# Overlapping the end of cross-attention with the start of the quantised feed-forward block, across the PE, ACT and DVE queues

A Trainium2 kernel in raw Bass, reviewed for correctness before it was run.

## The reference

~~~python
import numpy as np
import jax
import jax.numpy as jnp
def _softmax(x, axis=-1):
    return jax.nn.softmax(x, axis=axis)
def _gelu(x):
    return jax.nn.gelu(x, approximate=True)
def _silu(x):
    return jax.nn.silu(x)
def _sigmoid(x):
    return jax.nn.sigmoid(x)
def _layernorm(x, axis=-1, eps=1e-05):
    m = jnp.mean(x, axis=axis, keepdims=True)
    v = jnp.var(x, axis=axis, keepdims=True)
    return (x - m) / jnp.sqrt(v + eps)
def _scatter_add(tgt, idx, src, axis=0):
    return tgt.at[idx].add(src)
def _segment_sum(src, seg, n):
    return jax.ops.segment_sum(src, seg, n)
kernel_name = 'mk_decoder_postln_d1_seqx_r8_f1da6e'
def setup_inputs(seed: int=0):
    np.random.seed(seed)
    _w = jnp.asarray
    def _rec_inputs():
        import jax
        import jax.numpy as jnp
        _rk = jax.random.key(seed)
        x = -0.0002928 + 1 * jax.random.normal(jax.random.fold_in(_rk, 1), (16, 128, 128), jnp.float32)
        _lenS = 128 - jax.random.randint(jax.random.fold_in(_rk, 7), (16,), 0, max(1, 128 // 4) + 1, jnp.int32)
        _lenS2 = 128 - jax.random.randint(jax.random.fold_in(_rk, 8), (16,), 0, max(1, 128 // 4) + 1, jnp.int32)
        _ctx_1024P = jax.random.normal(jax.random.fold_in(_rk, 11), (16, 16, 128), jnp.float32)
        _ctx_1024c = jax.random.dirichlet(jax.random.fold_in(_rk, 511), 0.3 * jnp.ones((16,), jnp.float32), (16, 128))
        _ctx_1024t = jnp.einsum('bsk,bkd->bsd', _ctx_1024c, _ctx_1024P)
        _ctx_1024t = _ctx_1024t * jax.lax.rsqrt(jnp.mean(jnp.square(_ctx_1024t)) + 1e-12) * 0.953939
        ctx_1024 = -1.39393e-06 + 0.999914 * (_ctx_1024t + 0.3 * jax.random.normal(jax.random.fold_in(_rk, 611), (16, 128, 128), jnp.float32))
        _validS = jnp.arange(128)[None, :] < _lenS[:, None]
        _validS2 = jnp.arange(128)[None, :] < _lenS2[:, None]
        _causal = jnp.tril(jnp.ones((128, 128), dtype=bool))
        mask_BxS_bf1 = jnp.ones((16, 128), dtype=bool)
        return (x, ctx_1024, mask_BxS_bf1)
    x, ctx_1024, mask_BxS_bf1 = _rec_inputs()
    def _L0_attn_setup():
        import jax, jax.numpy as jnp
        import numpy as np
        BSZ, T, DM, N = (8, 512, 128, 64)
        LN_EPS = 1e-05
        key = jax.random.key(seed)
        ks = jax.random.split(key, 7)
        return {'x': jax.random.normal(ks[0], (BSZ, T, DM), jnp.float32), 'log_A': jax.random.normal(ks[1], (DM, N), jnp.float32) * 0.01 - 4.0, 'B_param': jax.random.normal(ks[2], (DM, N), jnp.float32) * 0.01, 'C_param': jax.random.normal(ks[3], (DM, N), jnp.float32) * 0.01, 'D_param': jnp.ones((DM,), jnp.float32), 'log_dt': jax.random.normal(ks[4], (DM,), jnp.float32) * 0.01 - 4.0, 'ln_gamma': jnp.ones((DM,), jnp.float32), 'ln_beta': jnp.zeros((DM,), jnp.float32), 'W_out': jax.random.normal(ks[5], (DM, DM), jnp.float32) / np.sqrt(DM).astype(np.float32), 'b_out': jnp.zeros((DM,), jnp.float32)}
    _L0_attn_all = _L0_attn_setup()
    _L0_attn_in = {k: v for k, v in _L0_attn_all.items() if k in ('log_A', 'B_param', 'C_param', 'D_param', 'log_dt', 'ln_gamma', 'ln_beta', 'W_out', 'b_out')}
    del _L0_attn_all
    def _L0_xattn_setup():
        import jax, jax.numpy as jnp
        import numpy as np
        NUM_HEADS = 16
        TOKEN_DIM = 128
        D_HEAD = TOKEN_DIM // NUM_HEADS
        def masked_softmax(scores, mask):
            scores = jnp.clip(scores, -50.0, 50.0)
            exp_scores = jnp.exp(scores)
            if mask is not None:
                exp_scores = jnp.where(mask, exp_scores, 0.0)
            denom = jnp.sum(exp_scores, axis=-1, keepdims=True)
            denom = jnp.where(denom <= 0.0, 1.0, denom)
            return exp_scores / denom
        key = jax.random.key(seed)
        ks = jax.random.split(key, 8)
        B, Sq, Sk = (2, 256, 256)
        scale = 1.0 / np.sqrt(TOKEN_DIM)
        return {'Q': jax.random.normal(ks[0], (B, Sq, TOKEN_DIM), dtype=jnp.float32), 'K': jax.random.normal(ks[1], (B, Sk, TOKEN_DIM), dtype=jnp.float32), 'V': jax.random.normal(ks[2], (B, Sk, TOKEN_DIM), dtype=jnp.float32), 'mask': jnp.ones((B, Sq), dtype=bool), 'W_q': jax.random.normal(ks[3], (TOKEN_DIM, TOKEN_DIM), dtype=jnp.float32) * scale, 'W_k': jax.random.normal(ks[4], (TOKEN_DIM, TOKEN_DIM), dtype=jnp.float32) * scale, 'W_v': jax.random.normal(ks[5], (TOKEN_DIM, TOKEN_DIM), dtype=jnp.float32) * scale, 'W_o': jax.random.normal(ks[6], (TOKEN_DIM, TOKEN_DIM), dtype=jnp.float32) * scale}
    _L0_xattn_all = _L0_xattn_setup()
    _L0_xattn_in = {k: v for k, v in _L0_xattn_all.items() if k in ('W_q', 'W_k', 'W_v', 'W_o')}
    del _L0_xattn_all
    def _L0_ffn_setup():
        import jax, jax.numpy as jnp
        import numpy as np
        HIDDEN = 128
        INNER = 512
        def _weight_quant(w):
            scale = 1.0 / jnp.clip(jnp.mean(jnp.abs(w)), 1e-05)
            wq = jnp.clip(jnp.round(w * scale), -1.0, 1.0) / scale
            return w + jax.lax.stop_gradient(wq - w)
        def _act_quant(x):
            scale = 127.0 / jnp.clip(jnp.max(jnp.abs(x), axis=-1, keepdims=True), 1e-05)
            xq = jnp.clip(jnp.round(x * scale), -128.0, 127.0) / scale
            return x + jax.lax.stop_gradient(xq - x)
        def _bitlinear(x, w):
            return jnp.einsum('bsi,oi->bso', _act_quant(x), _weight_quant(w))
        key = jax.random.key(seed)
        k0, k1, k2, k3 = jax.random.split(key, 4)
        x = jax.random.normal(k0, (4, 256, HIDDEN), dtype=jnp.float32)
        w_gate = jax.random.normal(k1, (INNER, HIDDEN), dtype=jnp.float32) / np.sqrt(HIDDEN)
        w_up = jax.random.normal(k2, (INNER, HIDDEN), dtype=jnp.float32) / np.sqrt(HIDDEN)
        w_down = jax.random.normal(k3, (HIDDEN, INNER), dtype=jnp.float32) / np.sqrt(INNER)
        return {'x': x, 'w_gate': w_gate, 'w_up': w_up, 'w_down': w_down}
    _L0_ffn_all = _L0_ffn_setup()
    _L0_ffn_in = {k: v for k, v in _L0_ffn_all.items() if k in ('w_gate', 'w_up', 'w_down')}
    del _L0_ffn_all
    return {'x': x, 'ctx_1024': ctx_1024, 'mask_BxS_bf1': mask_BxS_bf1, 'L0_attn_log_A': _L0_attn_in['log_A'], 'L0_attn_B_param': _L0_attn_in['B_param'], 'L0_attn_C_param': _L0_attn_in['C_param'], 'L0_attn_D_param': _L0_attn_in['D_param'], 'L0_attn_log_dt': _L0_attn_in['log_dt'], 'L0_attn_ln_gamma': _L0_attn_in['ln_gamma'], 'L0_attn_ln_beta': _L0_attn_in['ln_beta'], 'L0_attn_W_out': _L0_attn_in['W_out'], 'L0_attn_b_out': _L0_attn_in['b_out'], 'L0_xattn_W_q': _L0_xattn_in['W_q'], 'L0_xattn_W_k': _L0_xattn_in['W_k'], 'L0_xattn_W_v': _L0_xattn_in['W_v'], 'L0_xattn_W_o': _L0_xattn_in['W_o'], 'L0_ffn_w_gate': _L0_ffn_in['w_gate'], 'L0_ffn_w_up': _L0_ffn_in['w_up'], 'L0_ffn_w_down': _L0_ffn_in['w_down']}
def reference(x, ctx_1024, mask_BxS_bf1, L0_attn_log_A, L0_attn_B_param, L0_attn_C_param, L0_attn_D_param, L0_attn_log_dt, L0_attn_ln_gamma, L0_attn_ln_beta, L0_attn_W_out, L0_attn_b_out, L0_xattn_W_q, L0_xattn_W_k, L0_xattn_W_v, L0_xattn_W_o, L0_ffn_w_gate, L0_ffn_w_up, L0_ffn_w_down):
    import jax
    import jax.numpy as jnp
    def _L0_attn_ref(x, log_A, B_param, C_param, D_param, log_dt, ln_gamma, ln_beta, W_out, b_out):
        import jax, jax.numpy as jnp
        import numpy as np
        BSZ, T, DM, N = (8, 512, 128, 64)
        LN_EPS = 1e-05
        residual = x
        mu = jnp.mean(x, axis=-1, keepdims=True)
        var = jnp.mean(jnp.square(x - mu), axis=-1, keepdims=True)
        xn = (x - mu) / jnp.sqrt(var + LN_EPS) * ln_gamma + ln_beta
        dt = jnp.exp(log_dt)
        dA = jnp.exp(-jnp.exp(log_A) * dt[:, None])
        dB = B_param * dt[:, None]
        def step(h, u):
            h = dA * h + dB * u[..., None]
            y = jnp.einsum('dn,bdn->bd', C_param, h) + D_param * u
            return (h, y)
        h0 = jnp.zeros((x.shape[0], x.shape[2], dA.shape[1]), x.dtype)
        _, ys = jax.lax.scan(step, h0, jnp.swapaxes(xn, 0, 1))
        y = jnp.swapaxes(ys, 0, 1)
        y = jnp.einsum('btd,ed->bte', y, W_out) + b_out
        return residual + y
    def _L0_xattn_ref(Q, K, V, mask, W_q, W_k, W_v, W_o):
        import jax, jax.numpy as jnp
        import numpy as np
        NUM_HEADS = 16
        TOKEN_DIM = 128
        D_HEAD = TOKEN_DIM // NUM_HEADS
        def masked_softmax(scores, mask):
            scores = jnp.clip(scores, -50.0, 50.0)
            exp_scores = jnp.exp(scores)
            if mask is not None:
                exp_scores = jnp.where(mask, exp_scores, 0.0)
            denom = jnp.sum(exp_scores, axis=-1, keepdims=True)
            denom = jnp.where(denom <= 0.0, 1.0, denom)
            return exp_scores / denom
        B = Q.shape[0]
        q = (Q @ W_q.T).reshape(B, -1, NUM_HEADS, D_HEAD).transpose(0, 2, 1, 3)
        k = (K @ W_k.T).reshape(B, -1, NUM_HEADS, D_HEAD).transpose(0, 2, 1, 3)
        v = (V @ W_v.T).reshape(B, -1, NUM_HEADS, D_HEAD).transpose(0, 2, 1, 3)
        scores = jnp.einsum('bhqd,bhkd->bhqk', q, k) / np.sqrt(D_HEAD)
        m = mask[:, None, :, None] if mask is not None else None
        attn = masked_softmax(scores, m)
        out = jnp.einsum('bhqk,bhkd->bhqd', attn, v)
        out = out.transpose(0, 2, 1, 3).reshape(B, -1, NUM_HEADS * D_HEAD)
        return out @ W_o.T
    def _L0_ffn_ref(x, w_gate, w_up, w_down):
        import jax, jax.numpy as jnp
        import numpy as np
        HIDDEN = 128
        INNER = 512
        def _weight_quant(w):
            scale = 1.0 / jnp.clip(jnp.mean(jnp.abs(w)), 1e-05)
            wq = jnp.clip(jnp.round(w * scale), -1.0, 1.0) / scale
            return w + jax.lax.stop_gradient(wq - w)
        def _act_quant(x):
            scale = 127.0 / jnp.clip(jnp.max(jnp.abs(x), axis=-1, keepdims=True), 1e-05)
            xq = jnp.clip(jnp.round(x * scale), -128.0, 127.0) / scale
            return x + jax.lax.stop_gradient(xq - x)
        def _bitlinear(x, w):
            return jnp.einsum('bsi,oi->bso', _act_quant(x), _weight_quant(w))
        gate = jax.nn.silu(_bitlinear(x, w_gate))
        up = _bitlinear(x, w_up)
        return _bitlinear(gate * up, w_down)
    x = _layernorm(x + _L0_attn_ref(x, L0_attn_log_A, L0_attn_B_param, L0_attn_C_param, L0_attn_D_param, L0_attn_log_dt, L0_attn_ln_gamma, L0_attn_ln_beta, L0_attn_W_out, L0_attn_b_out), axis=-1)
    x = _layernorm(x + _L0_xattn_ref(x, ctx_1024, ctx_1024, mask_BxS_bf1, L0_xattn_W_q, L0_xattn_W_k, L0_xattn_W_v, L0_xattn_W_o), axis=-1)
    x = _layernorm(x + _L0_ffn_ref(x, L0_ffn_w_gate, L0_ffn_w_up, L0_ffn_w_down), axis=-1)
    return x
_drawn_inputs = setup_inputs
def setup_inputs(seed=0):
    import zlib
    import numpy as np
    out = dict(_drawn_inputs(seed))
    spreads = {'L0_attn_D_param': (1.0, 0.2),
     'L0_attn_ln_gamma': (1.0, 0.2),
     'L0_attn_ln_beta': (0.0, 0.1),
     'L0_attn_b_out': (0.0, 0.1)}
    factors = {'L0_attn_log_A': 8.0,
     'L0_attn_B_param': 8.0,
     'L0_attn_C_param': 8.0,
     'L0_attn_log_dt': 8.0}
    for name, (base, spread) in spreads.items():
        noise = np.random.default_rng([zlib.crc32(name.encode()), seed]).standard_normal(out[name].shape)
        drawn = base * np.exp(spread * noise) if base else spread * noise
        out[name] = jnp.asarray(drawn.astype(out[name].dtype))
    for name, factor in factors.items():
        out[name] = (out[name] * factor).astype(out[name].dtype)
    return out
~~~

## The kernel before

This version passed the check below.

Parts that the change does not touch are left out, as marked.

~~~python
import concourse.bass as bass
from concourse import mybir
from contextlib import ExitStack
B, T, D = 16, 128, 128
NS = 64
H, DH = 16, 8
INNER = 512
L, NL = 32, 4
PAIRS = B // 2
LN_EPS = 1e-5
QMIN = 1e-5
CLIP = 50.0
MAGIC = 12582912.0
def program(nc, xrev, xprm, ctxT, mask, heads_w, ssm, drow, rows, wfn, out):
    f32, bf16, u8 = mybir.dt.float32, mybir.dt.bfloat16, mybir.dt.uint8
    ALU, ACT, AX = mybir.AluOpType, mybir.ActivationFunctionType, mybir.AxisListType
    E50, EM50 = 5.184705528587072e21, 1.9287498479639178e-22
    KROWS = L - 1 + T
    PW = 2 * T
    SPLIT = 3 * 3 * DH
    ONE = DH
    ctx = ExitStack()
    with ctx:
        def sb(name, shape, dt=f32):
            return ctx.enter_context(nc.sbuf_tensor(name, shape, dt))
        def sem(name):
            return ctx.enter_context(nc.semaphore(name))
        def sems(names):
            return [sem(n) for n in names.split()]
        kpad = nc.dram_tensor("kpad", [4, KROWS * 32], f32, kind="Internal").ap()
        keys = nc.dram_tensor("keys", [PAIRS, DH * 3 * H * PW], bf16, kind="Internal").ap()
        queries = nc.dram_tensor("queries", [PAIRS, DH * 3 * H * PW], bf16, kind="Internal").ap()
        neghalf = sb("neghalf", [128, B])
        ones = sb("ones", [128, 128])
        zrow = sb("zrow", [4, (L - 1) * 32])
        Ws = sb("Ws", [128, 6, 128])
        Wk, Wv, Wq, Wo, Wout, idt = (Ws[:, i, :] for i in range(6))
        rowsB = sb("rowsB", [128, 3, D])
        gammaB, betaB, boutB = (rowsB[:, i, :] for i in range(3))
        Wf = sb("Wf", [128, 3, INNER])
        Wt = sb("Wt", [128, 3, INNER], bf16)
        mk8 = sb("mk8", [128, B], u8)
        mkf = sb("mkf", [128, B])
        ss = sb("ss", [NS, 4, D])
        la, ldt, bt, ct = (ss[:, i, :] for i in range(4))
        cbd = sb("cbd", [NS + 1, D])
        dec = sb("dec", [NS, D])
        X2 = sb("X2", [128, B, D])
        P1 = X2[0:NS + 1, :, :]
        P2 = sb("P2", [NS + 1, 8, D])
        KS = sb("KS", [128, 16, 32])
        Tz = sb("Tz", [128, 4, L, 32])
        U = sb("U", [128, NL, B, D])
# ... lines 54 to 61 left out
        nb0, nb1 = sb("nb0", [128, B]), sb("nb1", [128, B])
        wsum, mw, wsc = (sb(n, [128, 3]) for n in ("wsum", "mw", "wsc"))
        ctxs = x1T[:, :, :].rearrange("p (c b) t -> p c (b t)", c=4)
        K3 = sb("K3", [128, 4, 2, 3, PW], bf16)
# ... lines 66 to 72 left out
        RD = sb("RD", [128, 32])
        free = U[:, :, :, :].rearrange("p i b d -> p (i b d)")
        OS = free[:, 5632:6656].rearrange("p (a b c) -> p a b c", a=2, b=2)
        ON = free[:, 6656:6912].rearrange("p (b c) -> p b c", b=2)
# ... lines 77 to 80 left out
        ve2, rs2 = sb("ve2", [128, 2]), sb("rs2", [128, 2])
        am, amc, sx, cg, ff, ff127 = (sb(n, [128, B]) for n in ("am", "amc", "sx", "cg", "ff", "ff127"))
        mdn = sb("mdn", [128, 1])
        xm = free[:, 0:512].rearrange("p (a c) -> p a c", a=2)
        th = free[:, 512:1536].rearrange("p (a c) -> p a c", a=2)
# ... lines 86 to 95 left out
        PA = ctx.enter_context(nc.psum_tensor("PA", [128, 2048], f32))
        PB = [ctx.enter_context(nc.psum_tensor(f"PB{i}", [128, 512], f32)) for i in range(4)]
        def query_bank(n):
            return PB[n if n < 3 else 0][:, 0:PW]
        ld_x = [sem(f"ld_x{i}") for i in range(4)]
        ld_ctx = [sem(f"ld_ctx{i}") for i in range(2)]
# ... lines 102 to 119 left out
        qx_in = [sem(f"qx_in{i}") for i in range(2)]
        v_ready, scored, exped, clipped, pv_done, os_ready = sems("v_ready scored exped clipped pv_done os_ready")
        c1_done, rd_ready, on_ready, c2_done, ot_ready, c3_done, s2_ready = sems(
            "c1_done rd_ready on_ready c2_done ot_ready c3_done s2_ready")
        var2, rstd2, x2_ready, am_ready = sems("var2 rstd2 x2_ready am_ready")
        scales_ready, xm_ready, xt_done, xq_ready, gu_done, th_ready, h_ready = sems(
            "scales_ready xm_ready xt_done xq_ready gu_done th_ready h_ready")
        sc_ready, hm_ready, ht_done, hq_ready, dn_done, s3_ready = sems(
            "sc_ready hm_ready ht_done hq_ready dn_done s3_ready")
# ... lines 129 to 132 left out
        def _(sp):
# ... lines 134 to 148 left out
            def shift(half):
                sp.wait_ge(z_ready, 2 * half + 2)
                s = slice(8 * half, 8 * half + 8)
                sp.dma_start(U[0:T - L, 1, s, :], U[L:T, 0, s, :]).then_inc(u_dma, 16)
            def spread(c):
# ... lines 154 to 205 left out
        def _(pool):
# ... lines 207 to 248 left out
            for i in range(4):
                s = slice(4 * i, 4 * i + 4)
                norm_terms(i, var1, mv1, ve1, rs1, rstd1)
                if i == 3:
                    break
                did(g.tensor_scalar(nb1[:, s], mv1[:, s, 0], -1.0, None, ALU.mult))
                signal(g.tensor_tensor(nb1[:, s], nb1[:, s], rs1[:, s], ALU.mult), nb1_ready, i + 1)
            def norm2_terms(n):
                pool.wait_ge(var2, n + 1)
                did(g.tensor_scalar(ve2[:, :], mv2[:, :, 1], LN_EPS, None, ALU.add))
                signal(g.tensor_tensor(rs2[:, :], ve2[:, :], neghalf[:, 0:2], ALU.pow), rstd2, n + 1)
            for n in range(1, PAIRS):
# ... lines 261 to 266 left out
            for n in range(PAIRS):
                pool.wait_ge(var3, n + 1)
                did(g.tensor_scalar(ve3[:, n % 2, :], mv3[:, n % 2, :, 1], LN_EPS, None, ALU.add))
                signal(g.tensor_tensor(rs3[:, n % 2, :], ve3[:, n % 2, :], neghalf[:, 0:2], ALU.pow), rstd3, n + 1)
        @block.scalar
        def _(act):
            a = nc.scalar
            act.wait_ge(ld_ssm, 32)
            a.activation(ss[:, 0:2, :], ss[:, 0:2, :], ACT.Exp).then_inc(e_dt, 1)
            act.wait_ge(dec_ready, 1)
            for q in range(8):
                a.activation(P2[0:NS, q, :], dec[:, :], ACT.Exp, scale=-16.0 * q).then_inc(pow_ready, 1)
            for r in range(16):
                a.activation(P1[0:NS, r, :], dec[:, :], ACT.Exp, scale=-1.0 * r).then_inc(pow_ready, 1)
            def standardise(x, i, terms, rs, nb, ready):
                act.wait_ge(terms, i + 1)
                for b in range(4 * i, 4 * i + 4):
                    ins = a.activation(x[:, b, :], x[:, b, :], ACT.Identity, scale=rs[:, b:b + 1], bias=nb[:, b:b + 1])
                ins.then_inc(ready, 1)
            def keys_hi(c):
                act.wait_ge(k_proj, c + 1)
                a.activation(K3[:, c, :, 0, :], PB[c % 2][:, :].rearrange("p (j t) -> p j t", j=2),
                             ACT.Copy).then_inc(k_hi, 1)
                act.wait_ge(v_proj, c + 1)
                a.activation(Vc[:, 4 * c:4 * c + 4, :], PB[3 - c % 2][:, :].rearrange("p (b d) -> p b d", b=4),
                             ACT.Copy).then_inc(vc_ready, 1)
            def keys_mid(c):
                act.wait_ge(k_res, c + 1)
                a.activation(K3[:, c, :, 1, :], kres[:, c % 2, :].rearrange("p (j t) -> p j t", j=2),
                             ACT.Copy).then_inc(k_mid, 1)
            def shift(half, i):
                act.wait_ge(z_ready, 2 * half + 2)
                s = slice(8 * half, 8 * half + 8)
                a.activation(U[0:T - L * i, i, s, :], U[L * i:T, 0, s, :], ACT.Copy).then_inc(u_act, 1)
            standardise(U[:, 0], 0, nb0_ready, rs0, nb0, xhat_ready)
            standardise(U[:, 0], 1, nb0_ready, rs0, nb0, xhat_ready)
            act.wait_ge(k_done, 1)
            a.activation(KS[0:104, :, :], PB[2][0:104, :].rearrange("p (r d) -> p r d", d=32), ACT.Copy).then_inc(ks_ready, 1)
            keys_hi(0)
# ... lines 306 to 313 left out
            def x1T_evac(i):
                act.wait_ge(x1t_done, i + 1)
                a.activation(x1T[:, 4 * i:4 * i + 4, :], PA[:, 512 * i:512 * i + 512].rearrange("p (b t) -> p b t", b=4),
                             ACT.Copy).then_inc(x1T_ready, 1)
            def query_hi(n):
                act.wait_ge(q_proj, n + 1)
                if n >= 3:
                    act.wait_ge(queries_out[n % 3], 16 * (n // 3))
                a.activation(Q3[:, n % 3, 0, :], query_bank(n), ACT.Copy).then_inc(q_hi, 1)
            def query_mid(n):
                act.wait_ge(q_res, n + 1)
                a.activation(Q3[:, n % 3, 1, :], qres[:, n % 2, :], ACT.Copy).then_inc(q_mid, 1)
            def exp_half(u):
                act.wait_ge(scored, u + 1)
                if u >= 4:
                    act.wait_ge(pv_done, u - 3)
                a.activation(Eb[:, u % 4, :], PA[:, 1024 * (u % 2):1024 * (u % 2) + 1024], ACT.Exp,
                             scale=float(DH) ** -0.5).then_inc(exped, 1)
            def os_evac(n, bb):
                act.wait_ge(pv_done, 4 * n + 2 * bb + 2)
                if n >= 2:
                    act.wait_ge(c1_done, n - 1)
                a.activation(OS[:, n % 2, bb, :], PB[1 + bb][:, 0:256], ACT.Copy).then_inc(os_ready, 1)
            def ot_evac(n):
                act.wait_ge(c2_done, n + 1)
                if n >= 1:
                    act.wait_ge(c3_done, n)
                a.activation(OTs[:, :], PB[0][:, 256:512], ACT.Copy).then_inc(ot_ready, 1)
            standardise(x1, 0, nb1_ready, rs1, nb1, x1_ready)
            x1T_evac(0)
            query_hi(0)
            query_hi(1)
            query_mid(0)
            query_mid(1)
            standardise(x1, 1, nb1_ready, rs1, nb1, x1_ready)
            standardise(x1, 2, nb1_ready, rs1, nb1, x1_ready)
            x1T_evac(1)
            query_hi(2)
            x1T_evac(2)
            query_mid(2)
            x1T_evac(3)
            exp_half(0)
            exp_half(1)
            for n in range(PAIRS):
                exp_half(4 * n + 2)
                if n + 3 < PAIRS:
                    query_hi(n + 3)
                if n >= 1:
                    os_evac(n - 1, 1)
                exp_half(4 * n + 3)
                if n + 1 < PAIRS:
                    exp_half(4 * n + 4)
                if n >= 1:
                    ot_evac(n - 1)
                os_evac(n, 0)
                if n + 1 < PAIRS:
                    exp_half(4 * n + 5)
                if n + 3 < PAIRS:
                    query_mid(n + 3)
            os_evac(PAIRS - 1, 1)
            ot_evac(PAIRS - 1)
            def x_scale(n):
                if n >= 2:
                    act.wait_ge(xt_done, n - 1)
                for bb in range(2):
                    b = 2 * n + bb
                    ins = a.activation(xm[:, n % 2, 128 * bb:128 * bb + 128], X2[:, b, :], ACT.Copy,
                                       scale=sx[:, b:b + 1], bias=MAGIC)
                ins.then_inc(xm_ready, 1)
            def xq_evac(n):
                act.wait_ge(xt_done, n + 1)
                if n >= 2:
                    act.wait_ge(gu_done, 2 * n - 2)
                a.activation(xqT[:, n % 2, :], PB[2][:, 0:256], ACT.Copy, bias=-MAGIC).then_inc(xq_ready, 1)
            def silu(m):
                act.wait_ge(gu_done, m + 1)
                if m >= 2:
                    act.wait_ge(h_ready, m - 1)
                a.activation(th[:, m % 2, :], PA[:, 1024 * (m % 2):1024 * (m % 2) + 512], ACT.Silu,
                             scale=cg[:, m:m + 1]).then_inc(th_ready, 1)
            def h_scale(m):
                act.wait_ge(sc_ready, m // 2 + 1)
                if m >= 2:
                    act.wait_ge(ht_done, m - 1)
                n, bb = m // 2, m % 2
                a.activation(hm[:, bb, :], hp[:, n % 2, bb, :], ACT.Copy, scale=sm[:, n % 2, 3, bb:bb + 1],
                             bias=MAGIC).then_inc(hm_ready, 1)
            def hq_evac(m):
                act.wait_ge(ht_done, m + 1)
                if m >= 4:
                    act.wait_ge(dn_done, m // 2 - 1)
                a.activation(hq[:, (m // 2) % 2, m % 2, :, :], PB[m % 2][:, :].rearrange("p (c t) -> p c t", c=4),
                             ACT.Copy, bias=-MAGIC).then_inc(hq_ready, 1)
            act.wait_ge(scales_ready, 1)
            x_scale(0)
            x_scale(1)
            xq_evac(0)
            silu(0)
            silu(1)
            for n in range(PAIRS):
                if n >= 1:
                    hq_evac(2 * n - 2)
                    hq_evac(2 * n - 1)
                if n + 1 < PAIRS:
                    xq_evac(n + 1)
                if n + 2 < PAIRS:
                    x_scale(n + 2)
                if n + 1 < PAIRS:
                    silu(2 * n + 2)
                    silu(2 * n + 3)
                h_scale(2 * n)
                h_scale(2 * n + 1)
            hq_evac(B - 2)
            hq_evac(B - 1)
        @block.vector
        def _(dve):
            v = nc.vector
            done = [0]
            def mark(ins):
                done[0] += 1
                ins.then_inc(dve_did, 1)
                return done[0]
            def need(k):
                dve.wait_ge(dve_did, k)
            def stats(x, st, mv, bs, signal):
                for b in bs:
                    k = mark(v.bn_stats(st[:, b, :], x[:, b, :]))
                need(k)
                for b in bs:
                    ins = v.bn_aggr(mv[:, b, :], st[:, b, :])
                ins.then_inc(signal, 1)
            v.memset(PB[2][:, :], 0.0).then_inc(pb_zero, 1)
            k = mark(v.memset(P1[NS:NS + 1, 1:16, :], 0.0))
            k = mark(v.memset(P1[NS:NS + 1, 0, :], 1.0))
            k = mark(v.memset(P2[NS:NS + 1, 1:8, :], 0.0))
            need(mark(v.memset(P2[NS:NS + 1, 0, :], 1.0)))
            dve.wait_ge(e_dt, 1)
            v.tensor_tensor(dec[:, :], la, ldt, ALU.mult).then_inc(dec_ready, 1)
            need(mark(v.tensor_tensor(bt, bt, ldt, ALU.mult)))
            kc = mark(v.tensor_tensor(cbd[0:NS, :], bt, ct, ALU.mult))
            def shift_terms(i, mv, rs, nb, rstd, ready):
                s = slice(4 * i, 4 * i + 4)
                dve.wait_ge(rstd, i + 1)
                v.scalar_tensor_tensor(out=nb[:, s], in0=mv[:, s, 0], scalar=-1.0, in1=rs[:, s],
                                       op0=ALU.mult, op1=ALU.mult).then_inc(ready, 1)
            for i in range(4):
                dve.wait_ge(ld_x[i], 16)
                stats(U[:, 0], st0, mv0, range(4 * i, 4 * i + 4), var0)
                if i == 1:
                    dve.wait_ge(pow_ready, 8)
                    need(kc)
                    v.tensor_tensor(P2[:, :, :], P2[:, :, :],
                                    cbd[:, :].unsqueeze(1).to_broadcast([NS + 1, 8, D]),
                                    ALU.mult).then_inc(p2_ready, 1)
                if i in (1, 2):
                    shift_terms(i - 1, mv0, rs0, nb0, rstd0, nb0_ready)
            dve.wait_ge(ld_rows, 16)
            for i in range(2):
                s = slice(4 * i, 4 * i + 4)
                dve.wait_ge(xhat_ready, i + 1)
                need(mark(v.tensor_tensor(U[:, 0, s, :], U[:, 0, s, :],
                                          gammaB.unsqueeze(1).to_broadcast([128, 4, D]), ALU.mult)))
                v.tensor_tensor(U[:, 0, s, :], U[:, 0, s, :],
                                betaB.unsqueeze(1).to_broadcast([128, 4, D]), ALU.add).then_inc(z_ready, 1)
            for i in range(2, 4):
                dve.wait_ge(rstd0, i + 1)
                for b in range(4 * i, 4 * i + 4):
                    k = mark(v.scalar_tensor_tensor(out=U[:, 0, b, :], in0=U[:, 0, b, :], scalar=mv0[:, b, 0:1],
                                                    in1=gammaB, op0=ALU.subtract, op1=ALU.mult))
                for b in range(4 * i, 4 * i + 4):
                    need(k - 3 + b % 4)
                    ins = v.scalar_tensor_tensor(out=U[:, 0, b, :], in0=U[:, 0, b, :], scalar=rs0[:, b:b + 1],
                                                 in1=betaB, op0=ALU.mult, op1=ALU.add)
                ins.then_inc(z_ready, 1)
            def keys_res(c):
# ... lines 489 to 503 left out
            dve.wait_ge(wsum_done, 1)
            v.tensor_scalar(mw[:, :], PB[3][:, 0:3], 1.0 / (D * INNER), QMIN, ALU.mult, ALU.max).then_inc(mw_ready, 1)
            dve.wait_ge(mw_ready, 1)
            need(mark(v.reciprocal(wsc[:, :], mw[:, :])))
            for w in range(3):
                kw = mark(v.tensor_scalar(Wf[:, w, :], Wf[:, w, :], wsc[:, w:w + 1], MAGIC, ALU.mult, ALU.add))
            need(kw)
            kw = mark(v.tensor_scalar(Wf[:, :, :], Wf[:, :, :], -MAGIC, 1.0, ALU.add, ALU.min))
            dve.wait_ge(conv_done, 1)
            def turn(k):
# ... lines 514 to 516 left out
            def first_residual(i):
                s = slice(4 * i, 4 * i + 4)
                dve.wait_ge(wout_done, i + 1)
                dve.wait_ge(xb_ready, i + 1)
# ... lines 521 to 531 left out
            dve.wait_ge(ld_mask, 16)
            kmask = mark(v.tensor_copy(mkf[:, :], mk8[:, :]))
            def query_res(n):
                dve.wait_ge(q_hi, n + 1)
# ... lines 536 to 542 left out
            def clip_half(u):
                dve.wait_ge(exped, u + 1)
                v.tensor_scalar(Eb[:, u % 4, :], Eb[:, u % 4, :], E50, EM50, ALU.min, ALU.max).then_inc(clipped, 1)
            def normalise(n):
                dve.wait_ge(c1_done, n + 1)
                if n >= 1:
                    dve.wait_ge(c2_done, n)
                tr = PB[3][:, :].rearrange("p (h c) -> p h c", c=16)
                v.reciprocal(RD[:, :], tr[:, :, ONE]).then_inc(rd_ready, 1)
                dve.wait_ge(rd_ready, n + 1)
                v.tensor_tensor(ON[:, :, :].rearrange("p b (h c) -> p (b h) c", c=DH), tr[:, :, 0:DH],
                                RD[:, :].unsqueeze(2).to_broadcast([128, 32, DH]), ALU.mult).then_inc(on_ready, 1)
            def residual(n):
                dve.wait_ge(c3_done, n + 1)
                if n >= 1:
                    dve.wait_ge(x2_ready, n)
                for bb in range(2):
                    b = 2 * n + bb
                    ins = v.scalar_tensor_tensor(out=X2s[:, bb, :], in0=PB[3][:, 128 * bb:128 * bb + 128],
                                                 scalar=mkf[:, b:b + 1], in1=x1[:, b, :],
                                                 op0=ALU.mult, op1=ALU.add)
                ins.then_inc(s2_ready, 1)
                dve.wait_ge(s2_ready, n + 1)
                stats(X2s, st2, mv2, range(2), var2)
            def norm2(n):
                dve.wait_ge(rstd2, n + 1)
                for bb in range(2):
                    ins = v.tensor_scalar(X2[:, 2 * n + bb, :], X2s[:, bb, :], mv2[:, bb, 0:1], rs2[:, bb:bb + 1],
                                          ALU.subtract, ALU.mult)
                ins.then_inc(x2_ready, 1)
            def x2_max(n):
                dve.wait_ge(x2_ready, n + 1)
                v.tensor_reduce(am[:, 2 * n:2 * n + 2], X2[:, 2 * n:2 * n + 2, :], AX.X, ALU.max,
                                apply_absolute_value=True).then_inc(am_ready, 1)
            query_res(0)
            query_res(1)
            query_lo(0)
            query_lo(1)
            first_residual(3)
            dve.wait_ge(rstd1, 4)
            for b in range(12, 16):
                ins = v.tensor_scalar(x1[:, b, :], x1[:, b, :], mv1[:, b, 0:1], rs1[:, b:b + 1],
                                      ALU.subtract, ALU.mult)
            ins.then_inc(x1_last, 1)
            query_res(2)
            query_lo(2)
            need(kmask)
            need(kw)
            mark(v.tensor_scalar(Wt[:, :, :], Wf[:, :, :], -1.0, None, ALU.max))
            clip_half(0)
            for n in range(PAIRS):
                clip_half(4 * n + 1)
                if n >= 2:
                    residual(n - 2)
                if n >= 1 and n + 2 < PAIRS:
                    query_lo(n + 2)
                clip_half(4 * n + 2)
                if n + 3 < PAIRS:
                    query_res(n + 3)
                if n >= 1:
                    normalise(n - 1)
                clip_half(4 * n + 3)
                if n >= 2:
                    norm2(n - 2)
                if n + 1 < PAIRS:
                    clip_half(4 * n + 4)
                if n >= 2:
                    x2_max(n - 2)
            residual(PAIRS - 2)
            norm2(PAIRS - 2)
            normalise(PAIRS - 1)
            x2_max(PAIRS - 2)
            residual(PAIRS - 1)
            norm2(PAIRS - 1)
            x2_max(PAIRS - 1)
            dve.wait_ge(am_ready, PAIRS)
            need(mark(v.tensor_scalar(amc[:, :], am[:, :], QMIN, None, ALU.max)))
            mark(v.tensor_scalar(cg[:, :], amc[:, :], mw[:, 0:1], 1.0 / 127.0, ALU.mult, ALU.mult))
            k = mark(v.reciprocal(sx[:, :], amc[:, :]))
            mark(v.tensor_scalar(ff[:, :], amc[:, :], mw[:, 1:2], 1.0 / 127.0, ALU.mult, ALU.mult))
            need(k)
            mark(v.tensor_scalar(sx[:, :], sx[:, :], 127.0, None, ALU.mult))
            mark(v.tensor_scalar(ff127[:, :], amc[:, :], mw[:, 1:2], None, ALU.mult))
            need(mark(v.tensor_scalar(mdn[:, :], mw[:, 2:3], 1.0 / 127.0, None, ALU.mult)))
            v.tensor_copy(mdn[:, :], mdn[:, :]).then_inc(scales_ready, 1)
            dve.wait_ge(scales_ready, 1)
            def gated(m):
                n, bb = m // 2, m % 2
                o = 1024 * bb
                dve.wait_ge(th_ready, m + 1)
                if m >= 4:
                    dve.wait_ge(hm_ready, m - 3)
                v.tensor_tensor(hp[:, n % 2, bb, :], th[:, bb, :], PA[:, o + 512:o + 1024],
                                ALU.mult).then_inc(h_ready, 1)
            def h_scales(n):
                s = sm[:, n % 2, :, :]
                f = slice(2 * n, 2 * n + 2)
                dve.wait_ge(h_ready, 2 * n + 2)
                need(mark(v.tensor_reduce(s[:, 0, :], hp[:, n % 2, :, :], AX.X, ALU.max, apply_absolute_value=True)))
                need(mark(v.tensor_tensor(s[:, 1, :], s[:, 0, :], ff[:, f], ALU.mult)))
                need(mark(v.tensor_scalar(s[:, 1, :], s[:, 1, :], QMIN, None, ALU.max)))
                k = mark(v.reciprocal(s[:, 2, :], s[:, 1, :]))
                mark(v.tensor_scalar(od[:, n % 2, :], s[:, 1, :], mdn[:, :], None, ALU.mult))
                need(k)
                v.tensor_tensor(s[:, 3, :], s[:, 2, :], ff127[:, f], ALU.mult).then_inc(sc_ready, 1)
            def down(n):
                dve.wait_ge(dn_done, n + 1)
                for bb in range(2):
                    ins = v.scalar_tensor_tensor(out=s3[:, n % 2, bb, :], in0=PB[3][:, 128 * bb:128 * bb + 128],
                                                 scalar=od[:, n % 2, bb:bb + 1], in1=X2[:, 2 * n + bb, :],
                                                 op0=ALU.mult, op1=ALU.add)
                ins.then_inc(s3_ready, 1)
                dve.wait_ge(s3_ready, n + 1)
                stats(s3[:, n % 2], st3[:, n % 2], mv3[:, n % 2], range(2), var3)
            def norm3(n):
                dve.wait_ge(rstd3, n + 1)
                if n >= 2:
                    dve.wait_ge(out_dma[n % 2], 16 * (n // 2))
                for bb in range(2):
                    ins = v.tensor_scalar(yo[:, n % 2, bb, :], s3[:, n % 2, bb, :], mv3[:, n % 2, bb, 0:1],
                                          rs3[:, n % 2, bb:bb + 1], ALU.subtract, ALU.mult)
                ins.then_inc(y_ready, 1)
            for n in range(PAIRS):
                gated(2 * n)
                gated(2 * n + 1)
                h_scales(n)
                if n >= 2:
                    norm3(n - 2)
                if n >= 1:
                    down(n - 1)
            norm3(PAIRS - 2)
            down(PAIRS - 1)
            norm3(PAIRS - 1)
        @block.tensor
        def _(pe):
            t = nc.tensor
            def mm(o, l, r, start=True, stop=True):
                return t.matmul(o, l, r, start=start, stop=stop)
            pe.wait_ge(pow_ready, 24)
            pe.wait_ge(p2_ready, 1)
            pe.wait_ge(pb_zero, 1)
            for c in range(32):
                for j in range(4):
                    d = 32 * j + c
                    ins = mm(PB[2][32 * j:32 * j + 8, :].rearrange("p (r d) -> p r d", d=32)[:, :, c],
                             P2[:, :, d], P1[:, :, d])
            ins.then_inc(k_done, 1)
            pe.wait_ge(ld_w, 16)
            for c in range(4):
                pe.wait_ge(ld_ctx[c // 2], 16)
                if c >= 2:
                    pe.wait_ge(k_res, c - 1)
                    pe.wait_ge(vc_ready, c - 1)
# ... lines 696 to 725 left out
            def x1_turn(i):
                if i == 3:
                    pe.wait_ge(x1_last, 1)
                else:
                    pe.wait_ge(x1_ready, i + 1)
                pe.wait_ge(yT_ready, 4)
# ... lines 732 to 734 left out
            def project(n):
                pe.wait_ge(x1T_ready, n // 2 + 1)
                if n < 3:
                    pe.wait_ge(s1_ready, n + 1)
                else:
                    pe.wait_ge(q_res, n)
                if n >= 5:
                    pe.wait_ge(ot_ready, n - 4)
                mm(query_bank(n), Wq, x1T[:, 2 * n:2 * n + 2, :].rearrange("p b t -> p (b t)")).then_inc(q_proj, 1)
            def score_half(u):
# ... lines 745 to 748 left out
                if u >= 2:
                    pe.wait_ge(exped, u - 1)
                for j in range(8):
                    h = 8 * lh + j
# ... lines 753 to 756 left out
            def weigh_half(u):
                n, bb, lh = u // 4, (u // 2) % 2, u % 2
                pe.wait_ge(clipped, u + 1)
                if lh == 0:
                    pe.wait_ge(v_ready, 2 * n + bb + 1)
                    if n >= 1:
                        pe.wait_ge(os_ready, 2 * n - 1 + bb)
                for s in range(2):
                    for j in range(4):
# ... lines 766 to 770 left out
                ins.then_inc(pv_done, 1)
            def to_tokens(n):
                pe.wait_ge(os_ready, 2 * n + 2)
                if n >= 1:
                    pe.wait_ge(s2_ready, n)
                for bb in range(2):
                    for lh in range(2):
                        c = 256 * bb + 128 * lh
                        ins = t.transpose(PB[3][:, c:c + 128], OS[:, n % 2, bb, 128 * lh:128 * lh + 128], idt)
                ins.then_inc(c1_done, 1)
            def to_heads(n):
                pe.wait_ge(on_ready, n + 1)
                pe.wait_ge(q_res, min(n + 5, PAIRS))
# ... lines 784 to 787 left out
                ins.then_inc(c2_done, 1)
            def out_project(n):
                pe.wait_ge(ot_ready, n + 1)
                for bb in range(2):
# ... lines 792 to 794 left out
            project(0)
            project(1)
            x1_turn(1)
            x1_turn(2)
            project(2)
            x1_turn(3)
            pe.wait_ge(x1T_ready, 4)
            pe.wait_ge(q_res, 3)
            pe.wait_ge(vx_set, 4)
            score_half(0)
            score_half(1)
            for n in range(PAIRS):
                score_half(4 * n + 2)
                if n + 3 < PAIRS:
                    project(n + 3)
                weigh_half(4 * n)
                score_half(4 * n + 3)
                if n >= 1:
                    to_tokens(n - 1)
                weigh_half(4 * n + 1)
                if n + 1 < PAIRS:
                    score_half(4 * n + 4)
                if n >= 1:
                    to_heads(n - 1)
                weigh_half(4 * n + 2)
                if n + 1 < PAIRS:
                    score_half(4 * n + 5)
                weigh_half(4 * n + 3)
                if n >= 1:
                    out_project(n - 1)
            to_tokens(PAIRS - 1)
            to_heads(PAIRS - 1)
            out_project(PAIRS - 1)
            def x_turn(n):
                pe.wait_ge(xm_ready, n + 1)
                if n >= 1:
                    pe.wait_ge(xq_ready, n)
                for bb in range(2):
                    ins = t.transpose(PB[2][:, 128 * bb:128 * bb + 128], xm[:, n % 2, 128 * bb:128 * bb + 128], idt)
                ins.then_inc(xt_done, 1)
            def gate_up(m):
                n, bb = m // 2, m % 2
                pe.wait_ge(xq_ready, n + 1)
                if m >= 2:
                    pe.wait_ge(h_ready, m - 1)
                for w in range(2):
                    o = 1024 * bb + 512 * w
                    ins = mm(PA[:, o:o + 512], xqT[:, n % 2, 128 * bb:128 * bb + 128], Wt[:, w, :])
                ins.then_inc(gu_done, 1)
            def h_turn(m):
                pe.wait_ge(hm_ready, m + 1)
                if m >= 2:
                    pe.wait_ge(hq_ready, m - 1)
                for c in range(4):
                    ins = t.transpose(PB[m % 2][:, 128 * c:128 * c + 128], hm[:, m % 2, 128 * c:128 * c + 128], idt)
                ins.then_inc(ht_done, 1)
            def down(n):
                pe.wait_ge(hq_ready, 2 * n + 2)
                if n >= 1:
                    pe.wait_ge(s3_ready, n)
                for bb in range(2):
                    for c in range(4):
                        ins = mm(PB[3][:, 128 * bb:128 * bb + 128], hq[:, n % 2, bb, c, :],
                                 Wt[:, 2, 128 * c:128 * c + 128], start=c == 0, stop=c == 3)
                ins.then_inc(dn_done, 1)
            pe.wait_ge(s2_ready, PAIRS)
            x_turn(0)
            gate_up(0)
            gate_up(1)
            for n in range(PAIRS):
                if n + 1 < PAIRS:
                    x_turn(n + 1)
                    gate_up(2 * n + 2)
                    gate_up(2 * n + 3)
                if n >= 1:
                    down(n - 1)
                h_turn(2 * n)
                h_turn(2 * n + 1)
            down(PAIRS - 1)
def kernel(x, ctx_1024, mask_BxS_bf1, L0_attn_log_A, L0_attn_B_param, L0_attn_C_param, L0_attn_D_param,
           L0_attn_log_dt, L0_attn_ln_gamma, L0_attn_ln_beta, L0_attn_W_out, L0_attn_b_out, L0_xattn_W_q,
           L0_xattn_W_k, L0_xattn_W_v, L0_xattn_W_o, L0_ffn_w_gate, L0_ffn_w_up, L0_ffn_w_down):
    import numpy as np
    import concourse.bacc as bacc
    from concourse.bass_utils import run_bass_kernel_spmd
    def lay(a):
        return np.ascontiguousarray(a)
    x = np.asarray(x)
    ctx = np.asarray(ctx_1024)
    mask = np.asarray(mask_BxS_bf1).view(np.uint8)
    square = [np.asarray(w).T for w in (L0_xattn_W_k, L0_xattn_W_v, L0_xattn_W_q, L0_xattn_W_o, L0_attn_W_out)]
    dt_rows = np.broadcast_to(np.asarray(L0_attn_log_dt).reshape(1, D), (NS, D))
    rows = [np.asarray(r) for r in (L0_attn_ln_gamma, L0_attn_ln_beta, L0_attn_b_out)]
    down = np.asarray(L0_ffn_w_down).T.reshape(4, 128, D).transpose(1, 0, 2).reshape(128, INNER)
    arrays = {
        "xrev": lay(x[:, ::-1, :].transpose(1, 0, 2)),
        "xprm": lay(x.reshape(B, NL, L, D)[:, ::-1].reshape(B, T, D).transpose(1, 0, 2)),
        "ctxT": lay(ctx.transpose(2, 0, 1).reshape(D, B * T)),
        "mask": lay(mask.reshape(B, NL, L)[:, ::-1].reshape(B, T).T),
        "heads_w": lay(np.stack([*square, np.eye(128, dtype=np.float32)], axis=1)),
        "ssm": lay(np.stack([np.asarray(L0_attn_log_A).T, dt_rows, np.asarray(L0_attn_B_param).T,
                             np.asarray(L0_attn_C_param).T], axis=1)),
# ... lines 897 to 901 left out
    args = [nc.dram_tensor(n, a.shape, mybir.dt.from_np(a.dtype), kind="ExternalInput").ap()
            for n, a in arrays.items()]
    out = nc.dram_tensor("out", (T, B, D), mybir.dt.float32, kind="ExternalOutput").ap()
# ... lines 905 to 908 left out
~~~

## The change

The feed-forward phase used to start only after all eight attention pairs were finished and one batch of activation scales had been computed. This version splits the scale computation into a `scales(0, EARLY)` part for the first six pairs and a `scales(EARLY, PAIRS)` part for the last two, so `x_scale(0)` can start early. The last pair's `to_tokens`, `to_heads` and `out_project` are interleaved on the tensor engine with the first `x_turn` and `gate_up` steps. The scalar and vector queues are reordered to match, which fills the bubbles at the phase boundary.

~~~diff
--- before.py
+++ after.py
@@ -17,8 +17,9 @@
     E50, EM50 = 5.184705528587072e21, 1.9287498479639178e-22
     KROWS = L - 1 + T
     PW = 2 * T
     SPLIT = 3 * 3 * DH
+    EARLY = PAIRS - 2
     ONE = DH
     ctx = ExitStack()
     with ctx:
         def sb(name, shape, dt=f32):
@@ -369,11 +370,10 @@
                 if n + 1 < PAIRS:
                     exp_half(4 * n + 5)
                 if n + 3 < PAIRS:
                     query_mid(n + 3)
-            os_evac(PAIRS - 1, 1)
-            ot_evac(PAIRS - 1)
             def x_scale(n):
+                act.wait_ge(scales_ready, 1 if n < EARLY else 2)
                 if n >= 2:
                     act.wait_ge(xt_done, n - 1)
                 for bb in range(2):
                     b = 2 * n + bb
@@ -403,12 +403,13 @@
                 if m >= 4:
                     act.wait_ge(dn_done, m // 2 - 1)
                 a.activation(hq[:, (m // 2) % 2, m % 2, :, :], PB[m % 2][:, :].rearrange("p (c t) -> p c t", c=4),
                              ACT.Copy, bias=-MAGIC).then_inc(hq_ready, 1)
-            act.wait_ge(scales_ready, 1)
             x_scale(0)
+            os_evac(PAIRS - 1, 1)
+            xq_evac(0)
             x_scale(1)
-            xq_evac(0)
+            ot_evac(PAIRS - 1)
             silu(0)
             silu(1)
             for n in range(PAIRS):
                 if n >= 1:
@@ -607,26 +608,18 @@
                 if n + 1 < PAIRS:
                     clip_half(4 * n + 4)
                 if n >= 2:
                     x2_max(n - 2)
-            residual(PAIRS - 2)
-            norm2(PAIRS - 2)
-            normalise(PAIRS - 1)
-            x2_max(PAIRS - 2)
-            residual(PAIRS - 1)
-            norm2(PAIRS - 1)
-            x2_max(PAIRS - 1)
-            dve.wait_ge(am_ready, PAIRS)
-            need(mark(v.tensor_scalar(amc[:, :], am[:, :], QMIN, None, ALU.max)))
-            mark(v.tensor_scalar(cg[:, :], amc[:, :], mw[:, 0:1], 1.0 / 127.0, ALU.mult, ALU.mult))
-            k = mark(v.reciprocal(sx[:, :], amc[:, :]))
-            mark(v.tensor_scalar(ff[:, :], amc[:, :], mw[:, 1:2], 1.0 / 127.0, ALU.mult, ALU.mult))
-            need(k)
-            mark(v.tensor_scalar(sx[:, :], sx[:, :], 127.0, None, ALU.mult))
-            mark(v.tensor_scalar(ff127[:, :], amc[:, :], mw[:, 1:2], None, ALU.mult))
-            need(mark(v.tensor_scalar(mdn[:, :], mw[:, 2:3], 1.0 / 127.0, None, ALU.mult)))
-            v.tensor_copy(mdn[:, :], mdn[:, :]).then_inc(scales_ready, 1)
-            dve.wait_ge(scales_ready, 1)
+            def scales(lo, hi):
+                s = slice(2 * lo, 2 * hi)
+                dve.wait_ge(am_ready, hi)
+                need(mark(v.tensor_scalar(amc[:, s], am[:, s], QMIN, None, ALU.max)))
+                mark(v.tensor_scalar(cg[:, s], amc[:, s], mw[:, 0:1], 1.0 / 127.0, ALU.mult, ALU.mult))
+                k = mark(v.reciprocal(sx[:, s], amc[:, s]))
+                mark(v.tensor_scalar(ff[:, s], amc[:, s], mw[:, 1:2], 1.0 / 127.0, ALU.mult, ALU.mult))
+                mark(v.tensor_scalar(ff127[:, s], amc[:, s], mw[:, 1:2], None, ALU.mult))
+                need(k)
+                v.tensor_scalar(sx[:, s], sx[:, s], 127.0, None, ALU.mult).then_inc(scales_ready, 1)
             def gated(m):
                 n, bb = m // 2, m % 2
                 o = 1024 * bb
                 dve.wait_ge(th_ready, m + 1)
@@ -661,9 +654,22 @@
                 for bb in range(2):
                     ins = v.tensor_scalar(yo[:, n % 2, bb, :], s3[:, n % 2, bb, :], mv3[:, n % 2, bb, 0:1],
                                           rs3[:, n % 2, bb:bb + 1], ALU.subtract, ALU.mult)
                 ins.then_inc(y_ready, 1)
-            for n in range(PAIRS):
+            mark(v.tensor_scalar(mdn[:, :], mw[:, 2:3], 1.0 / 127.0, None, ALU.mult))
+            scales(0, EARLY)
+            normalise(PAIRS - 1)
+            residual(PAIRS - 2)
+            norm2(PAIRS - 2)
+            gated(0)
+            residual(PAIRS - 1)
+            gated(1)
+            x2_max(PAIRS - 2)
+            norm2(PAIRS - 1)
+            h_scales(0)
+            x2_max(PAIRS - 1)
+            scales(EARLY, PAIRS)
+            for n in range(1, PAIRS):
                 gated(2 * n)
                 gated(2 * n + 1)
                 h_scales(n)
                 if n >= 2:
@@ -821,11 +827,8 @@
                     score_half(4 * n + 5)
                 weigh_half(4 * n + 3)
                 if n >= 1:
                     out_project(n - 1)
-            to_tokens(PAIRS - 1)
-            to_heads(PAIRS - 1)
-            out_project(PAIRS - 1)
             def x_turn(n):
                 pe.wait_ge(xm_ready, n + 1)
                 if n >= 1:
                     pe.wait_ge(xq_ready, n)
@@ -856,15 +859,22 @@
                     for c in range(4):
                         ins = mm(PB[3][:, 128 * bb:128 * bb + 128], hq[:, n % 2, bb, c, :],
                                  Wt[:, 2, 128 * c:128 * c + 128], start=c == 0, stop=c == 3)
                 ins.then_inc(dn_done, 1)
-            pe.wait_ge(s2_ready, PAIRS)
+            pe.wait_ge(os_ready, 2 * PAIRS)
+            pe.wait_ge(exped, 4 * PAIRS)
             x_turn(0)
+            to_tokens(PAIRS - 1)
             gate_up(0)
             gate_up(1)
+            to_heads(PAIRS - 1)
+            x_turn(1)
+            out_project(PAIRS - 1)
+            pe.wait_ge(s2_ready, PAIRS)
             for n in range(PAIRS):
                 if n + 1 < PAIRS:
-                    x_turn(n + 1)
+                    if n >= 1:
+                        x_turn(n + 1)
                     gate_up(2 * n + 2)
                     gate_up(2 * n + 3)
                 if n >= 1:
                     down(n - 1)
~~~

## The check

The check is the build for the chip, then a run in the instruction-level simulator with its race detector on. The run must end, and the outputs must be finite and agree with the reference within bounds. The ways it can end:

A. it passes
B. a data race: two accesses to the same memory (SBUF, PSUM or DRAM) that nothing orders, a PSUM bank conflict among them
C. a semaphore race: a wait that different increments can meet, or an increment or clear that is not ordered with a wait and can change what the wait sees
D. deadlock or hang: instructions wait on each other for ever, whether the build finds the cycle, the simulator stops, or the run times out
E. NaN or inf turns up in an output or on the way
F. wrong values: finite, but they differ from the reference by more than the check allows
G. a read of memory that was never written or still holds another tile's data, or an access out of bounds
H. the build refuses the kernel: no space, an operand or instruction that the hardware rules do not allow, or a check of the builder such as low-precision accumulation
I. the chip stops the program with an error

## The review, before the run

`PAIRS` is 8 and `EARLY` is 6. The compute order within each engine is program order, so every moved wait has to be met by something earlier in the other queues.

**State when the attention loops end.**
- DVE has run `residual(0..5)`, `normalise(0..6)`, `norm2(0..5)` and `x2_max(0..5)`. So `s2_ready` = 6 and `am_ready` = 6.
- PE has run `to_tokens(0..6)`, `to_heads(0..6)` and `out_project(0..6)`. So `c1_done`, `c2_done` and `c3_done` reach 7.
- ACT has run up to `os_evac(7, 0)`.

**PSUM, early steps.**
- PB[2]: `x_turn(0)` overwrites what `os_evac(7, 1)` reads. `pe.wait_ge(os_ready, 2 * PAIRS)` orders the two. Safe.
- PA: `gate_up(0)` and `gate_up(1)` overwrite score banks. `pe.wait_ge(exped, 4 * PAIRS)` covers the last `exp_half`. Safe.
- PB[0]: `to_heads(7)` writes columns 256 to 511. `ot_evac(7)` reads them after `c2_done` reaches 8, and `h_turn(0)` comes after `s2_ready` reaches 8. Safe.

**Scales.** `scales(0, 6)` waits for `am_ready` ≥ 6, which is already met. It writes columns 0 to 11 and raises `scales_ready` to 1. `x_scale(n)` asks for 1 below pair 6 and 2 from there on, and the second call supplies 2. Each `amc` and `sx` read-after-write has a `need`. `mdn` is marked well before `h_scales` uses it, with several `need` calls between. Numerics are the same as before.

**xm and X2.** `x_scale(0)` and `x_scale(1)` read X2 rows whose `norm2` precedes the `x2_max` calls that `scales` waited on. The hidden aliasing of `free` cannot be fully checked. Only `xm` (columns 0 to 511) is newly written early, and OS and ON start at 5632.

**PB[3], the least trusted place.** This bank is shared. `to_tokens(n)` transposes into all 512 columns, `normalise(n)` reads those, `out_project(n)` appears to write the projection there, and `residual(n)` reads columns 0 to 255. The protection is in `to_tokens`: `if n >= 1: pe.wait_ge(s2_ready, n)`. It must not overwrite the bank until `residual(n - 1)` has read it.

For the last pair, `to_tokens(7)` therefore waits for `s2_ready` ≥ 7. The seventh increment comes from `residual(6)`.

The new DVE tail is `scales(0, EARLY)`, then `normalise(PAIRS - 1)`, then `residual(PAIRS - 2)`. `normalise(7)` begins with `dve.wait_ge(c1_done, n + 1)`, which is `c1_done` ≥ 8. Its eighth increment comes only from `to_tokens(7)`.

- DVE: `normalise(7)` waits for `c1_done` = 8, which stands at 7.
- PE: `to_tokens(7)` waits for `s2_ready` = 7, which stands at 6.
- `residual(6)`, which would raise `s2_ready`, sits behind `normalise(7)` in the DVE queue. Its own input is ready, since `c3_done` is already 7.

No other engine breaks this. ACT runs `x_scale(0)`, `os_evac(7, 1)`, `xq_evac(0)` and `x_scale(1)`, then stops in `ot_evac(7)` on `c2_done` ≥ 8. Pool stops in `norm2_terms(6)` on `var2` ≥ 7. Every shown increment of `s2_ready` is in `residual`, whose own `dve.wait_ge(s2_ready, n + 1)` assumes one per pair.

The old tail ran `residual(PAIRS - 2)` before `normalise(PAIRS - 1)`, and the steady loop also runs `residual(n - 2)` before `normalise(n - 1)`. Only the new tail reverses them. Removing the PE wait would not be a repair, because `to_tokens(7)` would then overwrite projection results that `residual(6)` has not read.

**Other suspicions.** The later tail order (`gated(0)`, `residual(7)`, `gated(1)`) looks consistent with the PE order, but execution cannot get there. No race is visible among the few instructions that run before the stop. No new operand form could make the build refuse the kernel.

Chances: A 2%, B 2%, C 0.5%, D 94%, E 0.3%, F 0.4%, G 0.3%, H 0.4%, I 0.1%.

Forecast: D

## The result

The version deadlocked.

~~~text
DeadlockException: Deadlock detected!
simulate(): machine quiescent with 23 timeline(s) still parked — deadlock:
  core 0 I-1319: parked on SemWait { wait: SyncWait { sync_type: semaphore, id: 189, ant_name: Some("c1_done"), wait_mode: sem_ge_imm, wait_value: Some(8), wait_reg: None }, receive_overhead_ns: 11 }
  core 0 I-174: parked on SemWait { wait: SyncWait { sync_type: semaphore, id: 215, ant_name: Some("y_ready"), wait_mode: sem_ge_imm, wait_value: Some(1), wait_reg: None }, receive_overhead_ns: 0 }
  core 0 I-2697: parked on DeviceAcquire { device: Engine { engine: PE, component: WAIT_STAGE }, role: OTHER, parts: DeviceParts { mask: 65535, mode: 0 } }
  core 0 I-2697: parked on SemWait { wait: SyncWait { sync_type: semaphore, id: 195, ant_name: Some("s2_ready"), wait_mode: sem_ge_imm, wait_value: Some(7), wait_reg: None }, receive_overhead_ns: 29 }
  core 0 I-2698: parked on DeviceAcquire { device: Engine { engine: PE, component: WAIT_STAGE }, role: OTHER, parts: DeviceParts { mask: 65535, mode: 0 } }
  core 0 I-2699: parked on DeviceAcquire { device: Engine { engine: PE, component: WAIT_STAGE }, role: OTHER, parts: DeviceParts { mask: 65535, mode: 0 } }
  core 0 I-2700: parked on DeviceAcquire { device: Engine { engine: PE, component: WAIT_STAGE }, role: OTHER, parts: DeviceParts { mask: 65535, mode: 0 } }
  core 0 I-2702: parked on DeviceAcquire { device: Engine { engine: PE, component: WAIT_STAGE }, role: OTHER, parts: DeviceParts { mask: 65535, mode: 0 } }
  core 0 I-2703: parked on DeviceAcquire { device: Engine { engine: PE, component: WAIT_STAGE }, role: OTHER, parts: DeviceParts { mask: 65535, mode: 0 } }
  core 0 I-2705: parked on DeviceAcquire { device: Engine { engine: PE, component: WAIT_STAGE }, role: OTHER, parts: DeviceParts { mask: 65535, mode: 0 } }
  core 0 I-2706: parked on DeviceAcquire { device: Engine { engine: PE, component: WAIT_STAGE }, role: OTHER, parts: DeviceParts { mask: 65535, mode: 0 } }
  core 0 I-362: parked on SemWait { wait: SyncWait { sync_type: semaphore, id: 196, ant_name: Some("var2"), wait_mode: sem_ge_imm, wait_value: Some(7), wait_reg: None }, receive_overhead_ns: 35 }
  core 0 I-364: parked on DeviceAcquire { device: Engine { engine: Pool, component: WAIT_STAGE }, role: OTHER, parts: DeviceParts { mask: 65535, mode: 0 } }
  core 0 I-366: parked on DeviceAcquire { device: Engine { engine: Pool, component: WAIT_STAGE }, role: OTHER, parts: DeviceParts { mask: 65535, mode: 0 } }
[cut]
~~~

## The repair

A later version passed the same check. Against the failing version:

~~~diff
--- before.py
+++ after.py
@@ -651,20 +651,20 @@
                 dve.wait_ge(rstd3, n + 1)
                 if n >= 2:
                     dve.wait_ge(out_dma[n % 2], 16 * (n // 2))
                 for bb in range(2):
                     ins = v.tensor_scalar(yo[:, n % 2, bb, :], s3[:, n % 2, bb, :], mv3[:, n % 2, bb, 0:1],
                                           rs3[:, n % 2, bb:bb + 1], ALU.subtract, ALU.mult)
                 ins.then_inc(y_ready, 1)
             mark(v.tensor_scalar(mdn[:, :], mw[:, 2:3], 1.0 / 127.0, None, ALU.mult))
             scales(0, EARLY)
+            residual(PAIRS - 2)
             normalise(PAIRS - 1)
-            residual(PAIRS - 2)
             norm2(PAIRS - 2)
             gated(0)
             residual(PAIRS - 1)
             gated(1)
             x2_max(PAIRS - 2)
             norm2(PAIRS - 1)
             h_scales(0)
             x2_max(PAIRS - 1)
             scales(EARLY, PAIRS)
~~~

## Why

The fault is the order of two lines in the new vector-engine tail: `normalise(PAIRS - 1)` stands before `residual(PAIRS - 2)`. With `PAIRS` = 8 these are `normalise(7)` and `residual(6)`.

**State at the start of the tail.**
- The vector engine's pair loop calls `residual(n - 2)` for n = 2 to 7, which is pairs 0 to 5. `s2_ready` therefore stands at 6.
- The tensor engine's pair loop calls `to_tokens(n - 1)` for n = 1 to 7, which is pairs 0 to 6. `c1_done` therefore stands at 7.

**Vector engine, in code order.** `normalise(7)` comes first and opens with `dve.wait_ge(c1_done, n + 1)`, a wait for 8. `residual(6)` stands behind it and holds the seventh increment of `s2_ready`, through `ins.then_inc(s2_ready, 1)`.

**Tensor engine, in code order.** After `x_turn(0)` comes `to_tokens(7)`. It opens with `pe.wait_ge(os_ready, 2 * n + 2)` and then `pe.wait_ge(s2_ready, n)`, a wait for 7. The transposes that follow hold the eighth increment of `c1_done`.

So each queue stops at a wait that stands ahead of the increment the other queue needs. The vector engine waits for the tensor engine's `to_tokens(7)`, and the tensor engine waits for the vector engine's `residual(6)`.

The message has both ends. I-1319 is parked on `c1_done` with `wait_value: Some(8)`. I-2697, on the PE wait stage, is parked on `s2_ready` with `wait_value: Some(7)`. Among the lines printed, only `normalise(7)` asks for the first. Of the PE lines printed, only `to_tokens(7)` asks for the second, since the other tail wait, `pe.wait_ge(s2_ready, PAIRS)`, asks for 8.

The rest of the printed entries are followers. `var2` at 7 is Pool's `norm2_terms(6)`, fed by the `stats` call inside `residual(6)`. `y_ready` at 1 has its waiter in lines left out above; its increment is in `norm3`, which is never reached. The other PE and Pool entries are parked on the wait stage of their engines.

**The repair** moves `residual(PAIRS - 2)` ahead of `normalise(PAIRS - 1)` and changes nothing else. `residual(6)` needs `c3_done` ≥ 7 and `x2_ready` ≥ 6. `out_project(6)` in the pair loop supplies the first, and `norm2(0)` to `norm2(5)` supply the second. It can therefore run at once, raise `s2_ready` to 7 and free `to_tokens(7)`, which raises `c1_done` to 8 and frees `normalise(7)`.

This is a cure. The wait in `to_tokens` remains and still keeps the transposes off PB[3] until `residual(6)` has read its columns. Deleting that wait instead would expose PB[3] to an overwrite (not run).

The rest of the change does not deadlock by itself, since it is the same in the repaired version, which passed: the split `scales`, the two-level `scales_ready` wait, and the interleaved scalar and tensor orders.

The printed message is cut after 14 lines of 23 parked timelines. The scalar engine's place, by the code `ot_evac(7)` waiting for `c2_done` ≥ 8, is not in the printed part.

## On a chip

The same cycle would hang the chip: each engine issues from its own instruction stream and waits on hardware semaphores, so neither wait could be met. This rests on the code's order and on the Trainium skill's page "Debugging Trainium Hangs", which lists an unsatisfiable set of semaphore waits as a cause of kernel hangs and describes how a stalled execute times out. It was not run on a chip.

## The review in hindsight

The review was right, and it named both parked waits with the values the tool printed. The deciding step was to take PB[3] as the shared bank, read its guard `pe.wait_ge(s2_ready, n)` with n = 7, and set it against the DVE tail: "`residual(6)`, which would raise `s2_ready`, sits behind `normalise(7)` in the DVE queue." It also checked that `residual(6)`'s own input was ready, predicted Pool's stop at `var2` ≥ 7, and noticed that both the old tail and the steady loop keep the opposite order. The repair restores that order.

One side remark is wrong. The review says of the aliased `free` region that "Only `xm` (columns 0 to 511) is newly written early". In the new order `silu(0)` also writes the first half of `th`, columns 512 to 1023 of the same region, before `residual(7)`, because `gated(0)` now precedes `residual(PAIRS - 1)`. The repaired version keeps this order and passed with the race detector on, so it did no harm, but that buffer was not examined.

## What to carry to other kernels

When the tail of a software pipeline is reordered across several in-order queues, write down each semaphore's value at the end of the steady loop and step the queues from there. For each wait, find the increment that meets it and check that nothing ahead of that increment in its own queue needs something behind the wait. A wait that protects a reused PSUM bank is also an ordering edge, so here the reader of one pair had to stay ahead of the consumer of the next pair's write. Compare the new tail with the order the steady loop keeps.
